# A change to a kernel

A Trainium2 kernel in raw Bass. Each change is traced through the code before it is run; then its result is given, and at the end why.

## The inputs

From the reference program:

~~~python
kernel_name = 'mk_adaln_d1_jaxref_r4_93bb07'
~~~

The reference program's inputs, by name, type and shape:

~~~text
L0_attn_x: float32 [4, 1024, 256]
L0_attn_Wq: float32 [256, 256]
L0_attn_Wk: float32 [256, 256]
L0_attn_Wv: float32 [256, 256]
L0_attn_Wo: float32 [256, 256]
L0_ffn_gate_w: float32 [16, 256]
L0_ffn_w_gate: float32 [16, 256, 128]
L0_ffn_w_up: float32 [16, 256, 128]
L0_ffn_w_down: float32 [16, 128, 256]
L0_ffn_ws_gate: float32 [256, 128]
L0_ffn_ws_up: float32 [256, 128]
L0_ffn_ws_down: float32 [128, 256]
L0_c: float32 [4, 256]
L0_wmod: float32 [256, 1536]
~~~

## The kernel

This version passes the check below. Parts that the changes do not touch are left out, as marked.

~~~python
from contextlib import ExitStack
import concourse.bass as bass
from concourse import mybir
ALU = mybir.AluOpType
ACT = mybir.ActivationFunctionType
AX = mybir.AxisListType
F32 = mybir.dt.float32
BF16 = mybir.dt.bfloat16
I32 = mybir.dt.int32
U32 = mybir.dt.uint32
ds = bass.ds
SP, PE = mybir.EngineType.SP, mybir.EngineType.PE
P = 128
MASKED = -1e30
EPS = 1e-5
SATURATED = 16.6355
UNROLL = 4
SPARE = 2 * UNROLL
def bass_adaln_attention_moe(nc, x, wq, wk, wv, wo, gate_w, w_gate, w_up, w_down, ws_gate, ws_up,
                             ws_down, cond, w_mod, out):
    B, T, D = x.shape
    NE, _, M = w_gate.shape
    H, SINKS, WINDOW = 16, 4, 128
    DH = D // H
    SCALE = DH ** -0.5
    TOPK, ROUTE_SCALE = 2, 2.5
    C = D // P
    HG = H * 32 // P
    TPB = T // P
    TILES = B * TPB
    GROUP = 4
    GPB = TPB // GROUP
    CAP = B * T // P + 1
    MAX_TILES = (B * T * TOPK - NE) // P + NE
    MAX_TILES += -MAX_TILES % UNROLL
    MIN_TILES = B * T * TOPK // P
    TABLE = MAX_TILES + UNROLL
    ROWS = (NE * CAP + SPARE) * P
    NB = B * SINKS
    DA = DH + 1
    DX = D + 2
    PAD = 2.0 ** 20
    NR = NE + 2 * M
    assert WINDOW == P and D == 2 * P and M == P and H * SINKS == 64
    with ExitStack() as ctx:
        def sb(name, shape, dt=F32):
            return ctx.enter_context(nc.sbuf_tensor(name, shape, dt))
        def sem(name):
            return ctx.enter_context(nc.semaphore(name))
        slots = nc.dram_tensor("slots", (ROWS, DX), F32, kind="Internal").ap()
        ys = nc.dram_tensor("ys", (TOPK * B * T + TABLE * P, D), F32, kind="Internal").ap()
        bank = [ctx.enter_context(nc.psum_tensor(f"bank{i}", [P, 512], F32)) for i in range(8)]
# ... lines 53 to 56 left out
        causal_b = sb("causal_b", [P, P], BF16)
        small_mask_b = sb("small_mask_b", [NB, B * H * SINKS], BF16)
        head_block = sb("head_block", [H * SINKS, H])
        quarter = sb("quarter", [P, 4])
        pick = sb("pick", [B, B, P])
        pick_rows = sb("pick_rows", [B, NB])
        expert_no = sb("expert_no", [P, NE])
        expert_row = sb("expert_row", [P, NE])
        minus_half = sb("minus_half", [P, 8])
# ... lines 66 to 68 left out
        h_sb = sb("h_sb", [P, TPB, DX])
        ht = sb("ht", [P, UNROLL, C, P])
        h_flat = h_sb[:].rearrange("p j d -> p (j d)")
        wq_in, wk_in = [h_flat[:, n * C * D:(n + 1) * C * D].rearrange("p (c d) -> p c d", c=C) for n in range(2)]
        gabs, gsign = [h_flat[0:B, (4 + 2 * n) * D:(6 + 2 * n) * D].rearrange("p (s d) -> p s d", s=2)
                       for n in range(2)]
        ht_flat = ht[:].rearrange("p k c n -> p (k c n)")
        sm_in, sm_xn = [ht_flat[0:2 * NB, n * D:(n + 1) * D] for n in range(2)]
        sm_q, sm_x1 = [ht_flat[0:NB, n * D:(n + 1) * D] for n in range(2, 4)]
        wq_pad = sb("wq_pad", [P, C, H * 32])
        wk_pad = sb("wk_pad", [P, C, H * 32])
        wv_sb = sb("wv_sb", [P, C, D])
        wo_sb = sb("wo_sb", [P, C, D])
        gate_in = sb("gate_in", [NE, D])
# ... lines 83 to 89 left out
        cond_t = sb("cond_t", [P, C, B])
        wmod_sb = sb("wmod_sb", [P, C, 6 * D])
        wmod_flat = wmod_sb[:].rearrange("p c n -> p (c n)")
        kt_flat = wmod_flat[:, 0:HG * 4 * P]
        kt_bd = kt_flat.rearrange("p (g i n) -> p g i n", g=HG, i=4)
        mod_col = sb("mod_col", [P, 2 * C * B])
        GA, SB_, CB, GB = range(4)
        NORMED = slice(0, 2), slice(2, TPB - 1), slice(TPB - 1, TPB)
        PT_BANK = 6, 6, 4, 6, 5
# ... lines 99 to 101 left out
        sm_mv = sb("sm_mv", [2 * NB, 2])
        sm_rstd = sb("sm_rstd", [2 * NB, 2])
        sm_h = sb("sm_h", [P, C, 2, B, SINKS])
        sm_q_t = sb("sm_q_t", [P, HG, NB])
        sink_kt = sb("sink_kt", [P, HG, 4, NB])
        sink_v = sb("sink_v", [H * SINKS, B * H * DA])
        sm_m = sb("sm_m", [NB, H])
        sm_p = sb("sm_p", [NB, B, H, SINKS])
# ... lines 110 to 116 left out
        at_rs = sb("at_rs", [P, 2])
        at_xn_sb = sb("at_xn_sb", [P, D])
        at_ht = sb("at_ht", [P, C, P])
        qt = sb("qt", [P, HG, P])
        v_aug = sb("v_aug", [P, H, DA])
        m_sink = sb("m_sink", [P, H])
        m_win = sb("m_win", [P, H])
        m_all = sb("m_all", [P, H])
        p_sink = sb("p_sink", [P, H, SINKS])
# ... lines 126 to 129 left out
        pt_win = sb("pt_win", [P, H, P])
# ... lines 131 to 182 left out
        QUAD = 4
        RING = NE * C * 2 * M // (QUAD * TOPK * D)
        got = w_gu[:].rearrange("p (t n d) -> p t n d", n=TOPK, d=D)
        names = """
        ld_cond ld_wmod ld_small ld_wqk ld_wv ld_ws ld_exp x_small pad_dmas
        const w_padded setup_t cond_ready mod_ps mod_rows mod_ready col_ps
        col_ready bc_ps bc_sb
        sm_veps sm_rs sm_xnr sm_chain sm_hr sm_proj sm_vps sm_kqr sm_vr sm_log sm_sub sm_exp sm_ptp sm_ptr
        sm_ops sm_or sm_otp sm_otr sm_out sm_done
        at_ch at_xn at_xnt at_h at_q at_k at_v at_qs at_ks at_kas at_vs at_log at_sub
        at_exp at_pt at_pts at_o at_on at_ot at_ots at_out at_x
        ln_ch ln_veps ln_rstd h_cent h_ready wsd_ready
        tr_ps tr_sb gu_ps tanh_ready act_ch act_ready aps_ready act_t_sb y_ps y_added lg_ready top_ch rt_ch masks rank_ps
# ... lines 196 to 198 left out
        S = {n: sem(n) for n in names}
# ... lines 200 to 206 left out
        def xcols(t):
            return xs[:, ds(t * D, D)]
        def mbc(b, kind, n=1):
            return mod_bc[:, ds(b * (4 * D) + kind * D, n * D)]
        class Chain:
            def __init__(self, eng, s, i=0, per=0, at=0):
                self.eng, self.s, self.i, self.per, self.n = eng, s, i, per, at
            def done(self, ins, alone=False):
                ins.then_inc(self.s, 1)
                self.n += 1
                wait = wait_apart if alone else type(self.eng).wait_ge
                wait(self.eng, self.s, self.i * self.per + self.n)
        def wait_apart(eng, s, value):
            eng.wait_ge(s, value)
            eng.sem_inc(S["waited_apart"], 1)
        def pad_experts(eng, engine, first):
            rows = nc.values_load_multi_w_load_instructions(
                misc[0:1, first:first + NE // 2], (engine,), min_val=0, max_val=ROWS - P,
                skip_runtime_bounds_check_because="a count of at most all tokens, on its expert's first row")[1]
            for row in rows:
                eng.dma_start(slots[ds(row, P), :], pads[:]).then_inc(S["pad_dmas"], 16)
        def tile_count(eng):
            last4 = eng.value_load(misc[0:1, NE:NE + 1], min_val=MIN_TILES // UNROLL - 1,
                                   max_val=MAX_TILES // UNROLL - 1)
            return last4, eng.snap(last4 + 1)
        def table(engine, first, n, top):
            return nc.values_load_multi_w_load_instructions(
                tab[0:1, ds(first, n)], (engine,), min_val=0, max_val=top,
                skip_runtime_bounds_check_because="the experts' numbers and tiles are clamped where the table is made")[1]
        block = ctx.enter_context(nc.Block())
        @block.sync
        def _(sp):
# ... lines 239 to 241 left out
                sp.dma_start(sm_in[b * SINKS:(b + 1) * SINKS, :], x[b, 0:SINKS, :]).then_inc(S["ld_small"], 16)
                late = x[b, T - P - SINKS:T - P, :]
                sp.dma_start(sm_in[NB + b * SINKS:NB + (b + 1) * SINKS, :], late).then_inc(S["ld_small"], 16)
            sp.dma_start(wq_in, chunks(wq)).then_inc(S["ld_wqk"], 16)
            sp.dma_start(wk_in, chunks(wk)).then_inc(S["ld_wqk"], 16)
            sp.dma_start(wv_sb[:], chunks(wv)).then_inc(S["ld_wv"], 16)
            sp.dma_start(wo_sb[:], chunks(wo)).then_inc(S["ld_wv"], 16)
            sp.dma_start(gate_in[:], gate_w).then_inc(S["ld_wqk"], 16)
            for b in range(B):
                dst = xs[:, b * TPB * D:(b + 1) * TPB * D].rearrange("p (j d) -> p j d", d=D)
                sp.dma_start(dst, x[b].rearrange("(j p) d -> p j d", p=P)).then_inc(ld_x[b], 16)
                if b == 0:
                    sp.dma_start(w_route[:, :, NE:NE + M], chunks(ws_gate)).then_inc(S["ld_ws"], 16)
# ... lines 255 to 280 left out
            def load(row, k):
                sp.dma_start(xt[:, k, :], slots[ds(row, P), :]).then_inc(xt_in[k], 16)
# ... lines 283 to 294 left out
            def load_rows(q):
                at = q % RING * QUAD
                sp.dma_start(got[:, at:at + QUAD, :, :],
                             ys[q * QUAD * TOPK * P:(q + 1) * QUAD * TOPK * P, :]
                             .rearrange("(t p n) d -> p t n d", t=QUAD, n=TOPK)).then_inc(got_in[q % RING], 16)
# ... lines 300 to 311 left out
        def _(pool):
            c = Chain(pool, S["const"])
            c.done(pool.memset(ident[:], 0.0))
            c.done(pool.affine_select(out=ident[:], in_=ident[:], pattern=[[-1, P]], compare_op=ALU.not_equal,
                                        fill=1.0, base=0, channel_multiplier=1))
            c.done(pool.memset(minus_half[:], -0.5))
            c.done(pool.memset(wq_pad[:], 0.0))
            c.done(pool.memset(wk_pad[:], 0.0))
            pool.wait_ge(S["sm_veps"], 1)
            pool.tensor_tensor(sm_rstd[:, 1:2], sm_rstd[:, 0:1], minus_half[0:2 * NB, 0:1], ALU.pow)\
                .then_inc(S["sm_rs"], 1)
            pool.wait_ge(S["ld_wqk"], 48)
            for src, dst in ((wq_in, wq_pad), (wk_in, wk_pad)):
                for k in range(C):
                    pool.tensor_copy(dst[:, k, :].rearrange("p (g i s) -> p i g s", i=4, s=32)[:, :, :, 0:DH],
                                     src[:, k, :].rearrange("p (i g s) -> p i g s", i=4, s=DH)).then_inc(S["w_padded"], 1)
            c.done(pool.memset(head_block[:], 1.0))
            c.done(pool.affine_select(out=head_block[:], in_=head_block[:], pattern=[[-SINKS, H]],
                                      compare_op=ALU.is_ge, fill=0.0, base=0, channel_multiplier=1))
            c.done(pool.affine_select(out=head_block[:], in_=head_block[:], pattern=[[SINKS, H]],
                                      compare_op=ALU.is_ge, fill=0.0, base=SINKS - 1, channel_multiplier=-1))
            c.done(pool.memset(quarter[:], 1.0))
            c.done(pool.affine_select(out=quarter[:], in_=quarter[:], pattern=[[-32, 4]],
                                      compare_op=ALU.is_ge, fill=0.0, base=0, channel_multiplier=1))
            c.done(pool.affine_select(out=quarter[:], in_=quarter[:], pattern=[[32, 4]],
                                      compare_op=ALU.is_ge, fill=0.0, base=31, channel_multiplier=-1))
            c.done(pool.tensor_copy(ident_b[:], ident[:]))
            c.done(pool.memset(small_mask_b[:], 0.0))
            c.done(pool.affine_select(out=small_mask_b[:], in_=small_mask_b[:],
                                      pattern=[[-SINKS, B], [0, H], [-1, SINKS]], compare_op=ALU.is_ge,
                                      fill=MASKED, base=0, channel_multiplier=1))
            c.done(pool.affine_select(out=small_mask_b[:], in_=small_mask_b[:],
                                      pattern=[[SINKS, B], [0, H], [0, SINKS]], compare_op=ALU.is_ge,
                                      fill=MASKED, base=SINKS - 1, channel_multiplier=-1))
            c.done(pool.memset(causal_b[:], 0.0))
            c.done(pool.affine_select(out=causal_b[:], in_=causal_b[:], pattern=[[-1, P]], compare_op=ALU.is_ge,
                                      fill=MASKED, base=0, channel_multiplier=1))
            c.done(pool.memset(pick[:], 0.0))
# ... lines 350 to 373 left out
            c.done(pool.iota(row_no[:], pattern=[[P, CAP - 1]], base=0, channel_multiplier=0,
                             allow_small_or_imprecise_dtypes=True))
            assert c.n == N_CONST
            pool.wait_ge(S["mod_ps"], 1)
            c.done(pool.memset(kt_flat, 0.0))
            pool.wait_ge(S["ld_ws"], 48)
            pool.wait_ge(S["bc_sb"], 2 * B)
            def rsqrt(b, n, r):
                pool.wait_ge(S["ln_veps"], b * 4 + n + 2)
                pool.tensor_tensor(rstd[:, r], veps[:, r], minus_half[:, r], ALU.pow).then_inc(S["ln_rstd"], 1)
            def scatter(j):
                for k in range(TOPK):
                    pool.indirect_dma_start(
                        out=slots, out_offset=bass.IndirectOffsetOnAxis(ap=slot_i[:, k, j:j + 1], axis=0),
                        in_=h_sb[:, j, :], in_offset=None).then_inc(scattered[j // 2], 16)
# ... lines 389 to 417 left out
            def put(t, k, u, n):
                wait_apart(pool, row_ready[k], n * 2)
                if u is not None:
                    wait_apart(pool, y_out[k], u * 16)
                pool.tensor_copy(row_i[:, k:k + 1], row_all[:, ds(t, 1)]).then_inc(S["row_copied"], 1)
                wait_apart(pool, ex_y_sb[k], n)
                wait_apart(pool, S["row_copied"], t + 1)
                pool.indirect_dma_start(out=ys, out_offset=bass.IndirectOffsetOnAxis(ap=row_i[:, k:k + 1], axis=0),
                                        in_=y_sb[:, k, :], in_offset=None).then_inc(y_out[k], 16)
# ... lines 427 to 437 left out
        def _(act):
# ... lines 439 to 459 left out
            def tanh(b, j):
                act.wait_ge(S["gu_ps"], b * TPB + j)
                act.activation(sg[:, (j - 1) % UNROLL, :], bank[1][:, NE:NE + M], ACT.Tanh, scale=0.5)\
                    .then_inc(S["tanh_ready"], 1)
            def act_copy(b, j):
                act.wait_ge(S["aps_ready"], b * TPB + j - 1)
                copy(act_t[:, (j - 2) % UNROLL, :], bank[2][:, 0:P]).then_inc(S["act_t_sb"], 1)
            def h_copy(b, j):
                act.wait_ge(S["tr_ps"], b * TPB + j + 1)
                copy(ht[:, j % UNROLL, :, :].rearrange("p c n -> p (c n)"), bank[0][:, 0:D]).then_inc(S["tr_sb"], 1)
            def at_exp(b, g):
                act.wait_ge(S["at_sub"], b * (HG + 1) + g + 1)
                p = p_win[:, 4 * g:4 * g + 4, :] if g < HG else p_sink[:]
                act.activation(p, p, ACT.Exp, scale=SCALE).then_inc(S["at_exp"], 1)
            def at_probs(b, g):
                act.wait_ge(S["at_pt"], b * (HG + 1) + g + 1)
                if g < HG:
                    copy(pt_win[:, 4 * g:4 * g + 4, :].rearrange("p h n -> p (h n)"), bank[PT_BANK[g]][:])\
                        .then_inc(S["at_pts"], 1)
                else:
                    copy(pt_sink[:], bank[PT_BANK[g]][0:H * SINKS, 0:P]).then_inc(S["at_pts"], 1)
            def batch(b, first=False):
# ... lines 482 to 484 left out
                h_copy(b, 0)
                tanh(b, 1)
                act.wait_ge(S["at_q"], b + 1)
                copy(qt[:].rearrange("p g n -> p (g n)"), bank[4][:]).then_inc(S["at_qs"], 1)
                act.wait_ge(S["at_k"], b + 1)
                for i in (2, 3):
                    r = slice(32 * i, 32 * i + 32)
                    copy(kt_bd[r, :, i, :], bank[5][r, :].rearrange("p (g n) -> p g n", g=HG)).then_inc(S["at_kas"], 1)
                if not first:
                    act_copy(b, 1)
                act.wait_ge(S["at_v"], b + 1)
                copy(v_aug[:, :, 0:DH], bank[6][:, 0:D].rearrange("p (h s) -> p h s", s=DH)).then_inc(S["at_vs"], 1)
                h_copy(b, 1)
                tanh(b, 2)
# ... lines 499 to 539 left out
            def ex_h(k, n):
                act.wait_ge(ex_tr_ps[k], n)
                copy(ht[:, k, :, :].rearrange("p c n -> p (c n)"), bank[k % 2][:, 0:D]).then_inc(ex_ht[k], 1)
            def ex_s(k, n):
                act.wait_ge(ex_gu_ps[k], n)
                act.activation(sg[:, k, :], bank[2 + k % 2][:, 0:M], ACT.Silu).then_inc(ex_silu[k], 1)
# ... lines 546 to 562 left out
        def _(pe):
            mm = nc.tensor.matmul
            def transpose(o, i):
                n = i.shape[0]
                return nc.tensor.transpose(o, i, ident[0:n, 0:n])
# ... lines 568 to 589 left out
            for k in range(C):
                last = transpose(bank[0][:, k * 2 * NB:(k + 1) * 2 * NB], sm_xn[:, k * P:(k + 1) * P])
            last.then_inc(S["setup_t"], 1)
            pe.wait_ge(S["sm_hr"], C * B)
            pe.wait_ge(S["w_padded"], 2 * C)
            pe.wait_ge(S["col_ready"], 3)
            for n, w in enumerate((wk_pad, wq_pad)):
                for g in range(HG):
                    o = (n * HG + g) * NB
                    for k in range(C):
                        last = mm(bank[1][:, o:o + NB], w[:, k, g * P:(g + 1) * P],
                                  sm_h[:, k, n, :, :].rearrange("p b i -> p (b i)"), start=(k == 0),
                                  stop=(k == C - 1))
            last.then_inc(S["sm_proj"], 1)
# ... lines 604 to 618 left out
            mm(bank[6][0:NB, 0:D], pick_rows[:], mod[:, 2 * D:3 * D], start=True, stop=True)\
                .then_inc(S["bc_ps"], 1)
            pe.wait_ge(S["bc_sb"], 2 * B)
            pe.wait_ge(S["sm_kqr"], 1 + HG)
            logits = bank[4][0:NB, 0:B * H * SINKS].rearrange("q (b h k) -> q b h k", b=B, h=H)
            mm(bank[4][0:NB, 0:B * H * SINKS], ident_b[0:NB, 0:NB], small_mask_b[:], start=True, stop=False,
               skip_group_check=True)
            for g in range(HG):
                last = mm(logits.rearrange("q b (i g) k -> q g i b k", g=HG)[:, g], sm_q_t[:, g, :],
                          sink_kt[:, g, :, :].rearrange("p i (b k) -> p i b k", b=B), start=False,
                          stop=(g == HG - 1), skip_group_check=True)
            last.then_inc(S["sm_log"], 1)
            pe.wait_ge(S["sm_exp"], 1)
            for b in range(B):
# ... lines 633 to 651 left out
            def at_tr(b):
                pe.wait_ge(S["at_xn"], b + 1)
                for k in range(C):
                    last = transpose(bank[7][:, k * P:(k + 1) * P], at_xn_sb[:, k * P:(k + 1) * P])
                last.then_inc(S["at_xnt"], 1)
            def at_qkv(b):
                pe.wait_ge(S["at_h"], b * C + C)
                for w, o, s in ((wq_pad, bank[4], "at_q"), (wk_pad, bank[5], "at_k")):
                    for g in range(HG):
                        for k in range(C):
                            last = mm(o[:, g * P:(g + 1) * P], w[:, k, g * P:(g + 1) * P], at_ht[:, k, :],
                                      start=(k == 0), stop=(k == C - 1))
                    last.then_inc(S[s], 1)
                for k in range(C):
                    last = mm(bank[6][:, 0:D], at_ht[:, k, :], wv_sb[:, k, :], start=(k == 0), stop=(k == C - 1))
                last.then_inc(S["at_v"], 1)
            def at_sinks(b):
                pe.wait_ge(S["at_qs"], b + 1)
                for g in range(HG):
                    last = mm(bank[7][:, g * 4 * SINKS:(g + 1) * 4 * SINKS], qt[:, g, :],
                              sink_kt[:, g, :, ds(b * SINKS, SINKS)], start=True, stop=True)
                last.then_inc(S["at_log"], 1)
            def at_logits(b, g):
                o = bank[4 + g % 2][:]
                if g >= 2:
                    pe.wait_ge(S["at_sub"], b * (HG + 1) + g - 1)
                mm(o, ident_b[:], causal_b[:].unsqueeze(1).to_broadcast([P, 4, P]), start=True, stop=False,
                   skip_group_check=True)
                mm(o, qt[:, g, :], kt_bd[:, g, :, :].rearrange("p i n -> p (i n)"), start=False, stop=True,
                   skip_group_check=True).then_inc(S["at_log"], 1)
            def at_probs_t(b, g):
                (wait_apart if g == HG else type(pe).wait_ge)(pe, S["at_exp"], b * (HG + 1) + g + 1)
                if g in (1, 3):
                    pe.wait_ge(S["at_pts"], b * (HG + 1) + (g + 1) // 2)
                if g == HG:
                    transpose(bank[PT_BANK[g]][0:H * SINKS, 0:P], p_sink[:].rearrange("q h k -> q (h k)"))\
                        .then_inc(S["at_pt"], 1)
                    return
                for i in range(4):
                    last = transpose(bank[PT_BANK[g]][:, i * P:(i + 1) * P], p_win[:, 4 * g + i, :])
                last.then_inc(S["at_pt"], 1)
            def at_values(b):
                wait_apart(pe, S["at_pts"], b * (HG + 1) + HG + 1)
                mm(bank[7][:, 0:H * DA], pt_sink[:], sink_v[:, ds(b * (H * DA), H * DA)], start=True, stop=False,
                   skip_group_check=True)
                for n in range(H):
                    h = 4 * (n % 4) + n // 4
                    last = mm(bank[7][:, h * DA:(h + 1) * DA], pt_win[:, n, :], v_aug[:, h, :], start=False,
                              stop=(n == H - 1), skip_group_check=True)
                last.then_inc(S["at_o"], 1)
            def at_out_t(b):
                pe.wait_ge(S["at_on"], b + 1)
                for k in range(C):
                    last = transpose(bank[6][:, k * P:(k + 1) * P],
                                     o_n[:].rearrange("q h s -> q (h s)")[:, k * P:(k + 1) * P])
                last.then_inc(S["at_ot"], 1)
            def at_project(b):
                pe.wait_ge(S["at_ots"], b + 1)
                for k in range(C):
                    last = mm(bank[5][:, 0:D], o_t[:, k, :], wo_sb[:, k, :], start=(k == 0), stop=(k == C - 1))
                last.then_inc(S["at_out"], 1)
            def tr(b, j):
                pe.wait_ge(S["h_ready"], b * TPB + j + 1)
                for k in range(C):
                    last = transpose(bank[0][:, k * P:(k + 1) * P], h_sb[:, j, k * P:(k + 1) * P])
                last.then_inc(S["tr_ps"], 1)
            def gate_up(b, j, first=False):
                pe.wait_ge(S["tr_sb"], b * TPB + j)
                if not first or j >= 2:
                    pe.wait_ge(S["act_ready"], b * TPB + j - 1)
                    pe.wait_ge(S["lg_ready"], b * TPB + j - 1)
                for k in range(C):
                    last = mm(bank[1][:, 0:NR], ht[:, (j - 1) % UNROLL, k, :], w_route[:, k, :],
                              start=(k == 0), stop=(k == C - 1))
                last.then_inc(S["gu_ps"], 1)
            def act_tr(b, j, first=False):
                pe.wait_ge(S["act_ready"], b * TPB + j - 1)
                if not first or j >= 3:
                    pe.wait_ge(S["act_t_sb"], b * TPB + j - 2)
                transpose(bank[2][:, 0:P], act_sb[:, (j - 2) % UNROLL, :]).then_inc(S["aps_ready"], 1)
            def down(b, j, first=False):
                pe.wait_ge(S["act_t_sb"], b * TPB + j - 2)
                if j == 3:
                    pe.wait_ge(S["wsd_ready"], b + 1)
                if not first or j >= 4:
                    pe.wait_ge(S["y_added"], b * TPB + j - 3)
                if j == 2 or j == GROUP + 2:
                    pe.wait_ge(S["rank_read"], b * GPB + j // GROUP)
                mm(bank[3][:, 0:D], act_t[:, (j - 3) % UNROLL, :], wsd_gated[:], start=True, stop=True)\
                    .then_inc(S["y_ps"], 1)
# ... lines 742 to 755 left out
            def batch(b, first=False):
                for j in range(TPB):
# ... lines 758 to 761 left out
                        at_qkv(b)
                    elif j == 2:
                        at_sinks(b)
                        pe.wait_ge(S["at_ks"], b * 2 + 2)
                        pe.wait_ge(S["at_kas"], b * 2 + 2)
                        at_logits(b, 0)
                        at_logits(b, 1)
                    elif j == 3:
                        at_logits(b, 2)
                        pe.wait_ge(S["at_vs"], b + 1)
                        at_probs_t(b, 0)
                    elif j == 4:
# ... lines 774 to 814 left out
            def ex_tr(k, n):
                pe.wait_ge(xt_in[k], n * 16)
                for c in range(C):
                    last = transpose(bank[k % 2][:, c * P:(c + 1) * P], xt[:, k, c * P:(c + 1) * P])
                last.then_inc(ex_tr_ps[k], 1)
            def ex_gu(k, e, n):
                pe.wait_ge(ex_ht[k], n)
                for c in range(C):
                    last = mm(bank[2 + k % 2][:, 0:2 * M], ht[:, k, c, :], w_gu[:, ds(e + c * NE * 2 * M, 2 * M)],
                              start=(c == 0), stop=(c == C - 1))
                last.then_inc(ex_gu_ps[k], 1)
            def ex_at(k, n):
                pe.wait_ge(ex_act_sb[k], n)
                transpose(bank[4 + k % 2][:, 0:P], act_sb[:, k, :]).then_inc(ex_at_ps[k], 1)
            def ex_dn(k, e, n):
                pe.wait_ge(ex_at_sb[k], n)
                mm(bank[6 + k % 2][:, 0:D], act_t[:, k, :], w_dn[:, ds(e, D)], start=True, stop=True)\
                    .then_inc(ex_y_ps[k], 1)
# ... lines 833 to 854 left out
        def _(dve):
# ... lines 856 to 860 left out
            v.tensor_scalar(sm_rstd[:, 0:1], sm_mv[:, 1:2], EPS, None, ALU.add).then_inc(S["sm_veps"], 1)
# ... lines 862 to 887 left out
                v.tensor_copy(mod[:, n * 2 * D:(n + 1) * 2 * D], bank[4 + n][0:B, :]).then_inc(S["mod_rows"], 1)
# ... lines 889 to 895 left out
            v.tensor_scalar(mod[:, 4 * D:5 * D], mod[:, 4 * D:5 * D], 1.0, None, ALU.add)\
                .then_inc(S["mod_ready"], 1)
            dve.wait_ge(S["sm_proj"], 1)
            dve.wait_ge(S["const"], N_CONST)
            v.tensor_copy(sm_q_t[:].rearrange("p g q -> p (g q)"), bank[1][:, HG * NB:2 * HG * NB])\
                .then_inc(S["sm_kqr"], 1)
            for g in range(HG):
                v.tensor_tensor(sink_kt[:, g, :, :],
                                bank[1][:, g * NB:(g + 1) * NB].unsqueeze(1).to_broadcast([P, 4, NB]),
                                quarter[:].unsqueeze(2).to_broadcast([P, 4, NB]), ALU.mult)\
                    .then_inc(S["sm_kqr"], 1)
            dve.wait_ge(S["sm_vps"], 1)
            dve.wait_ge(S["const"], N_CONST)
            sv = sink_v[:].rearrange("p (b h s) -> p b h s", b=B, h=H)
            for b in range(B):
# ... lines 911 to 935 left out
            dve.wait_ge(S["ld_ws"], 48)
            for b in range(B):
                dve.wait_ge(ld_x[b], 16)
            ls = bank[7][:, 0:H * SINKS].rearrange("q (n k) -> q n k", n=H)
            lws = [bank[4 + g % 2][:].rearrange("q (h k) -> q h k", h=4) for g in range(HG)]
            def at_norm(b, at):
                at.done(v.bn_stats(at_stats[:], xcols(b * TPB + TPB - 1)), alone=True)
                at.done(v.bn_aggr(at_mv[:], at_stats[:]))
                v.tensor_scalar(at_rs[:, 0:1], at_mv[:, 1:2], EPS, None, ALU.add).then_inc(S["ln_veps"], 1)
            def at_xn(b):
                dve.wait_ge(S["ln_rstd"], b * 4 + 1)
                v.tensor_scalar(at_xn_sb[:], xcols(b * TPB + TPB - 1), at_mv[:, 0:1], at_rs[:, 1:2], ALU.subtract,
                                ALU.mult).then_inc(S["at_xn"], 1)
            def at_modulate(b):
                dve.wait_ge(S["at_xnt"], b + 1)
                for k in range(C):
                    v.tensor_scalar(at_ht[:, k, :], bank[7][:, k * P:(k + 1) * P],
                                    mod_col[:, ds(b + (C + k) * B, 1)], mod_col[:, ds(b + k * B, 1)],
                                    ALU.mult, ALU.add).then_inc(S["at_h"], 1)
            def at_keys(b):
                dve.wait_ge(S["at_k"], b + 1)
                for i in (0, 1):
                    r = slice(32 * i, 32 * i + 32)
                    v.tensor_copy(kt_bd[r, :, i, :], bank[5][r, :].rearrange("p (g n) -> p g n", g=HG))\
                        .then_inc(S["at_ks"], 1)
            def at_sink_max(b, at):
                dve.wait_ge(S["at_log"], b * (HG + 1) + 1)
                at.done(v.tensor_reduce(m_sink[:], ls, AX.X, ALU.max))
            def at_less_max(b, g, at):
                dve.wait_ge(S["at_log"], b * (HG + 1) + g + 2)
                hs = slice(4 * g, 4 * g + 4)
                at.done(v.tensor_reduce(m_win[:, hs], lws[g], AX.X, ALU.max))
                at.done(v.tensor_tensor(m_all[:, hs], m_win[:, hs], m_sink[:, hs], ALU.max))
                v.tensor_tensor(p_win[:, hs, :], lws[g], m_all[:, hs].unsqueeze(2).to_broadcast([P, 4, P]),
                                ALU.subtract).then_inc(S["at_sub"], 1)
            def at_sinks_less_max(b):
                v.tensor_tensor(p_sink[:].rearrange("q (i g) k -> q g i k", g=HG),
                                bank[7][:, 0:H * SINKS].rearrange("q (g i k) -> q g i k", g=HG, i=4),
                                m_all[:].rearrange("q (g i) -> q g i", g=HG).unsqueeze(3)
                                .to_broadcast([P, HG, 4, SINKS]), ALU.subtract).then_inc(S["at_sub"], 1)
            def at_normalise(b, at):
                dve.wait_ge(S["at_o"], b + 1)
                ob = bank[7][:, 0:H * DA].rearrange("q (h s) -> q h s", h=H)
                at.done(v.reciprocal(rden[:], ob[:, :, DH]))
                v.tensor_tensor(o_n[:], ob[:, :, 0:DH], rden[:].unsqueeze(2).to_broadcast([P, H, DH]), ALU.mult)\
                    .then_inc(S["at_on"], 1)
            def at_add(b, at):
                dve.wait_ge(S["at_out"], b + 1)
                at.done(v.tensor_tensor(o_g[:], bank[5][:, 0:D], mbc(b, GA), ALU.mult))
                tail = xcols(b * TPB + TPB - 1)
                v.tensor_tensor(tail, tail, o_g[:], ALU.add).then_inc(S["at_x"], 1)
                assert at.n == AT_CH, at.n
            def norm_stats(b, n, ln):
                r = range(TPB)[NORMED[n]]
                for j in r:
                    v.bn_stats(st[:, j, :], xcols(b * TPB + j)).then_inc(S["ln_ch"], 1)
                    ln.n += 1
                wait_apart(dve, S["ln_ch"], b * (2 * TPB) + ln.n)
                for j in r:
                    v.bn_aggr(mv[:, j, :], st[:, j, :]).then_inc(S["ln_ch"], 1)
                    ln.n += 1
                dve.wait_ge(S["ln_ch"], b * (2 * TPB) + ln.n)
                v.tensor_scalar(veps[:, NORMED[n]], mv[:, NORMED[n], 1], EPS, None, ALU.add)\
                    .then_inc(S["ln_veps"], 1)
            def h_tile(b, j, first):
                dve.wait_ge(S["ln_rstd"], b * 4 + (2 if j < 2 else 3 if j < TPB - 1 else 4))
                v.scalar_tensor_tensor(centred[:, j % 2, :], xcols(b * TPB + j), mv[:, j, 0:1], mbc(b, CB),
                                       ALU.subtract, ALU.mult).then_inc(S["h_cent"], 1)
                if not first:
                    dve.wait_ge(scattered[j // 2], b * (2 * 16 * TOPK))
                wait_apart(dve, S["h_cent"], b * TPB + j + 1)
                v.scalar_tensor_tensor(h_sb[:, j, 0:D], centred[:, j % 2, :], rstd[:, j:j + 1], mbc(b, SB_),
                                       ALU.mult, ALU.add).then_inc(S["h_ready"], 1)
# ... lines 1009 to 1022 left out
            def add_y(b, j):
                dve.wait_ge(S["y_ps"], b * TPB + j - 2)
                x = xcols(b * TPB + j - 3)
                v.tensor_tensor(x, x, bank[3][:, 0:D], ALU.add).then_inc(S["y_added"], 1)
# ... lines 1027 to 1158 left out
            def ex_act(k, n):
                dve.wait_ge(ex_silu[k], n)
                v.tensor_tensor(act_sb[:, k, :], bank[2 + k % 2][:, M:2 * M], sg[:, k, :], ALU.mult)\
                    .then_inc(ex_act_sb[k], 1)
            def ex_at(k, n):
                dve.wait_ge(ex_at_ps[k], n)
                v.tensor_copy(act_t[:, k, :], bank[4 + k % 2][:, 0:P]).then_inc(ex_at_sb[k], 1)
            def ex_y(k, n, stored):
                dve.wait_ge(ex_y_ps[k], n)
                if stored is not None:
                    dve.wait_ge(y_out[k], stored * 16)
                v.tensor_copy(y_sb[:, k, :], bank[6 + k % 2][:, 0:D]).then_inc(ex_y_sb[k], 1)
            def rows(t, k, n):
                dve.wait_ge(xt_in[k], n * 16)
                v.scalar_tensor_tensor(row_f[:, k:k + 1], xt[:, k, D + 1:DX], tile_e[:, ds(t, 1)],
                                       xt[:, k, D:D + 1], ALU.not_equal, ALU.add).then_inc(row_ready[k], 1)
                wait_apart(dve, row_ready[k], n * 2 - 1)
                v.tensor_tensor(row_all[:, ds(t, 1)], row_f[:, k:k + 1], pad_row[:, ds(t, 1)], ALU.min)\
                    .then_inc(row_ready[k], 1)
# ... lines 1178 to 1195 left out
            for t in range(TILES):
                k = t % (RING * QUAD)
                dve.wait_ge(S["part_ready"], t + 1)
                v.scalar_tensor_tensor(got[:, k, 1, :], got[:, k, 1, :], w_tok[:, t + TILES:t + TILES + 1],
                                       got[:, k, 0, :], ALU.mult, ALU.add).then_inc(S["both_ready"], 1)
                dve.wait_ge(S["both_ready"], t + 1)
                v.tensor_tensor(got[:, k, 0, :], got[:, k, 1, :], mbc(t // TPB, GB), ALU.mult)\
                    .then_inc(S["gated_ready"], 1)
N_CONST = 35
AT_CH = 13
RT_CH = 11
_INS = ["L0_attn_x", "L0_attn_Wq", "L0_attn_Wk", "L0_attn_Wv", "L0_attn_Wo", "L0_ffn_gate_w", "L0_ffn_w_gate",
        "L0_ffn_w_up", "L0_ffn_w_down", "L0_ffn_ws_gate", "L0_ffn_ws_up", "L0_ffn_ws_down", "L0_c", "L0_wmod"]
_OUTS = [((4, 1024, 256), "float32")]
def kernel(**inputs):
# ... lines 1211 to 1216 left out
    for name in _INS:
        a = _np.ascontiguousarray(inputs[name])
        arrays[f"in_{name}_dram"] = a
        args.append(nc.dram_tensor(f"in_{name}_dram", a.shape, _mybir.dt.from_np(a.dtype), kind="ExternalInput").ap())
    for i, (shape, dtype) in enumerate(_OUTS):
        dt = _mybir.dt.from_np(_np.dtype(dtype))
        args.append(nc.dram_tensor(f"out_{i}_dram", shape, dt, kind="ExternalOutput").ap())
# ... lines 1224 to 1228 left out
~~~

## The check

Each version is built for the chip and then run in the instruction-level simulator with its race detector on. The run must end, and the outputs must be finite and agree with the reference within bounds. A version can fail by a data race, a semaphore race, a deadlock, NaN or inf, wrong values, a read of memory that it has not written, or a refusal by the build. The simulator fills memory that was never written with NaN and refuses most reads of bytes that still belong to an earlier tile.

## Change 1, to the kernel above

~~~diff
--- before.py
+++ after.py
@@ -25,7 +25,8 @@
     SCALE = DH ** -0.5
     TOPK, ROUTE_SCALE = 2, 2.5
     C = D // P
-    HG = H * 32 // P
+    CH = H // C
+    HG = H // 4
     TPB = T // P
     TILES = B * TPB
     GROUP = 4
@@ -57,7 +58,7 @@
         causal_b = sb("causal_b", [P, P], BF16)
         small_mask_b = sb("small_mask_b", [NB, B * H * SINKS], BF16)
         head_block = sb("head_block", [H * SINKS, H])
-        quarter = sb("quarter", [P, 4])
+        own_rows = sb("own_rows", [P, CH])
         pick = sb("pick", [B, B, P])
         pick_rows = sb("pick_rows", [B, NB])
         expert_no = sb("expert_no", [P, NE])
@@ -69,14 +70,13 @@
         h_sb = sb("h_sb", [P, TPB, DX])
         ht = sb("ht", [P, UNROLL, C, P])
         h_flat = h_sb[:].rearrange("p j d -> p (j d)")
-        wq_in, wk_in = [h_flat[:, n * C * D:(n + 1) * C * D].rearrange("p (c d) -> p c d", c=C) for n in range(2)]
         gabs, gsign = [h_flat[0:B, (4 + 2 * n) * D:(6 + 2 * n) * D].rearrange("p (s d) -> p s d", s=2)
                        for n in range(2)]
         ht_flat = ht[:].rearrange("p k c n -> p (k c n)")
         sm_in, sm_xn = [ht_flat[0:2 * NB, n * D:(n + 1) * D] for n in range(2)]
         sm_q, sm_x1 = [ht_flat[0:NB, n * D:(n + 1) * D] for n in range(2, 4)]
-        wq_pad = sb("wq_pad", [P, C, H * 32])
-        wk_pad = sb("wk_pad", [P, C, H * 32])
+        wq_sb = sb("wq_sb", [P, C, D])
+        wk_sb = sb("wk_sb", [P, C, D])
         wv_sb = sb("wv_sb", [P, C, D])
         wo_sb = sb("wo_sb", [P, C, D])
         gate_in = sb("gate_in", [NE, D])
@@ -90,8 +90,7 @@
         cond_t = sb("cond_t", [P, C, B])
         wmod_sb = sb("wmod_sb", [P, C, 6 * D])
         wmod_flat = wmod_sb[:].rearrange("p c n -> p (c n)")
-        kt_flat = wmod_flat[:, 0:HG * 4 * P]
-        kt_bd = kt_flat.rearrange("p (g i n) -> p g i n", g=HG, i=4)
+        kt_bd = wmod_flat[:, 0:H * P].rearrange("p (c i n) -> p c i n", c=C, i=CH)
         mod_col = sb("mod_col", [P, 2 * C * B])
         GA, SB_, CB, GB = range(4)
         NORMED = slice(0, 2), slice(2, TPB - 1), slice(TPB - 1, TPB)
@@ -102,8 +101,8 @@
         sm_mv = sb("sm_mv", [2 * NB, 2])
         sm_rstd = sb("sm_rstd", [2 * NB, 2])
         sm_h = sb("sm_h", [P, C, 2, B, SINKS])
-        sm_q_t = sb("sm_q_t", [P, HG, NB])
-        sink_kt = sb("sink_kt", [P, HG, 4, NB])
+        sm_q_t = sb("sm_q_t", [P, C, NB])
+        sink_kt = sb("sink_kt", [P, C, CH, NB])
         sink_v = sb("sink_v", [H * SINKS, B * H * DA])
         sm_m = sb("sm_m", [NB, H])
         sm_p = sb("sm_p", [NB, B, H, SINKS])
@@ -117,7 +116,7 @@
         at_rs = sb("at_rs", [P, 2])
         at_xn_sb = sb("at_xn_sb", [P, D])
         at_ht = sb("at_ht", [P, C, P])
-        qt = sb("qt", [P, HG, P])
+        qt = sb("qt", [P, C, P])
         v_aug = sb("v_aug", [P, H, DA])
         m_sink = sb("m_sink", [P, H])
         m_win = sb("m_win", [P, H])
@@ -185,11 +184,11 @@
         got = w_gu[:].rearrange("p (t n d) -> p t n d", n=TOPK, d=D)
         names = """
         ld_cond ld_wmod ld_small ld_wqk ld_wv ld_ws ld_exp x_small pad_dmas
-        const w_padded setup_t cond_ready mod_ps mod_rows mod_ready col_ps
+        const setup_t cond_ready mod_ps mod_rows mod_ready col_ps
         col_ready bc_ps bc_sb
         sm_veps sm_rs sm_xnr sm_chain sm_hr sm_proj sm_vps sm_kqr sm_vr sm_log sm_sub sm_exp sm_ptp sm_ptr
         sm_ops sm_or sm_otp sm_otr sm_out sm_done
-        at_ch at_xn at_xnt at_h at_q at_k at_v at_qs at_ks at_kas at_vs at_log at_sub
+        at_ch at_xn at_xnt at_h at_q at_k at_v at_qs at_ks at_vs at_log at_sub
         at_exp at_pt at_pts at_o at_on at_ot at_ots at_out at_x
         ln_ch ln_veps ln_rstd h_cent h_ready wsd_ready
         tr_ps tr_sb gu_ps tanh_ready act_ch act_ready aps_ready act_t_sb y_ps y_added lg_ready top_ch rt_ch masks rank_ps
@@ -242,8 +241,8 @@
                 sp.dma_start(sm_in[b * SINKS:(b + 1) * SINKS, :], x[b, 0:SINKS, :]).then_inc(S["ld_small"], 16)
                 late = x[b, T - P - SINKS:T - P, :]
                 sp.dma_start(sm_in[NB + b * SINKS:NB + (b + 1) * SINKS, :], late).then_inc(S["ld_small"], 16)
-            sp.dma_start(wq_in, chunks(wq)).then_inc(S["ld_wqk"], 16)
-            sp.dma_start(wk_in, chunks(wk)).then_inc(S["ld_wqk"], 16)
+            sp.dma_start(wq_sb[:], chunks(wq)).then_inc(S["ld_wqk"], 16)
+            sp.dma_start(wk_sb[:], chunks(wk)).then_inc(S["ld_wqk"], 16)
             sp.dma_start(wv_sb[:], chunks(wv)).then_inc(S["ld_wv"], 16)
             sp.dma_start(wo_sb[:], chunks(wo)).then_inc(S["ld_wv"], 16)
             sp.dma_start(gate_in[:], gate_w).then_inc(S["ld_wqk"], 16)
@@ -315,26 +314,16 @@
             c.done(pool.affine_select(out=ident[:], in_=ident[:], pattern=[[-1, P]], compare_op=ALU.not_equal,
                                         fill=1.0, base=0, channel_multiplier=1))
             c.done(pool.memset(minus_half[:], -0.5))
-            c.done(pool.memset(wq_pad[:], 0.0))
-            c.done(pool.memset(wk_pad[:], 0.0))
-            pool.wait_ge(S["sm_veps"], 1)
-            pool.tensor_tensor(sm_rstd[:, 1:2], sm_rstd[:, 0:1], minus_half[0:2 * NB, 0:1], ALU.pow)\
-                .then_inc(S["sm_rs"], 1)
-            pool.wait_ge(S["ld_wqk"], 48)
-            for src, dst in ((wq_in, wq_pad), (wk_in, wk_pad)):
-                for k in range(C):
-                    pool.tensor_copy(dst[:, k, :].rearrange("p (g i s) -> p i g s", i=4, s=32)[:, :, :, 0:DH],
-                                     src[:, k, :].rearrange("p (i g s) -> p i g s", i=4, s=DH)).then_inc(S["w_padded"], 1)
             c.done(pool.memset(head_block[:], 1.0))
             c.done(pool.affine_select(out=head_block[:], in_=head_block[:], pattern=[[-SINKS, H]],
                                       compare_op=ALU.is_ge, fill=0.0, base=0, channel_multiplier=1))
             c.done(pool.affine_select(out=head_block[:], in_=head_block[:], pattern=[[SINKS, H]],
                                       compare_op=ALU.is_ge, fill=0.0, base=SINKS - 1, channel_multiplier=-1))
-            c.done(pool.memset(quarter[:], 1.0))
-            c.done(pool.affine_select(out=quarter[:], in_=quarter[:], pattern=[[-32, 4]],
+            c.done(pool.memset(own_rows[:], 1.0))
+            c.done(pool.affine_select(out=own_rows[:], in_=own_rows[:], pattern=[[-DH, CH]],
                                       compare_op=ALU.is_ge, fill=0.0, base=0, channel_multiplier=1))
-            c.done(pool.affine_select(out=quarter[:], in_=quarter[:], pattern=[[32, 4]],
-                                      compare_op=ALU.is_ge, fill=0.0, base=31, channel_multiplier=-1))
+            c.done(pool.affine_select(out=own_rows[:], in_=own_rows[:], pattern=[[DH, CH]],
+                                      compare_op=ALU.is_ge, fill=0.0, base=DH - 1, channel_multiplier=-1))
             c.done(pool.tensor_copy(ident_b[:], ident[:]))
             c.done(pool.memset(small_mask_b[:], 0.0))
             c.done(pool.affine_select(out=small_mask_b[:], in_=small_mask_b[:],
@@ -343,6 +332,9 @@
             c.done(pool.affine_select(out=small_mask_b[:], in_=small_mask_b[:],
                                       pattern=[[SINKS, B], [0, H], [0, SINKS]], compare_op=ALU.is_ge,
                                       fill=MASKED, base=SINKS - 1, channel_multiplier=-1))
+            pool.wait_ge(S["sm_veps"], 1)
+            pool.tensor_tensor(sm_rstd[:, 1:2], sm_rstd[:, 0:1], minus_half[0:2 * NB, 0:1], ALU.pow)\
+                .then_inc(S["sm_rs"], 1)
             c.done(pool.memset(causal_b[:], 0.0))
             c.done(pool.affine_select(out=causal_b[:], in_=causal_b[:], pattern=[[-1, P]], compare_op=ALU.is_ge,
                                       fill=MASKED, base=0, channel_multiplier=1))
@@ -374,8 +366,6 @@
             c.done(pool.iota(row_no[:], pattern=[[P, CAP - 1]], base=0, channel_multiplier=0,
                              allow_small_or_imprecise_dtypes=True))
             assert c.n == N_CONST
-            pool.wait_ge(S["mod_ps"], 1)
-            c.done(pool.memset(kt_flat, 0.0))
             pool.wait_ge(S["ld_ws"], 48)
             pool.wait_ge(S["bc_sb"], 2 * B)
             def rsqrt(b, n, r):
@@ -485,11 +475,7 @@
                 h_copy(b, 0)
                 tanh(b, 1)
                 act.wait_ge(S["at_q"], b + 1)
-                copy(qt[:].rearrange("p g n -> p (g n)"), bank[4][:]).then_inc(S["at_qs"], 1)
-                act.wait_ge(S["at_k"], b + 1)
-                for i in (2, 3):
-                    r = slice(32 * i, 32 * i + 32)
-                    copy(kt_bd[r, :, i, :], bank[5][r, :].rearrange("p (g n) -> p g n", g=HG)).then_inc(S["at_kas"], 1)
+                copy(qt[:].rearrange("p c n -> p (c n)"), bank[4][:, 0:D]).then_inc(S["at_qs"], 1)
                 if not first:
                     act_copy(b, 1)
                 act.wait_ge(S["at_v"], b + 1)
@@ -591,13 +577,12 @@
                 last = transpose(bank[0][:, k * 2 * NB:(k + 1) * 2 * NB], sm_xn[:, k * P:(k + 1) * P])
             last.then_inc(S["setup_t"], 1)
             pe.wait_ge(S["sm_hr"], C * B)
-            pe.wait_ge(S["w_padded"], 2 * C)
             pe.wait_ge(S["col_ready"], 3)
-            for n, w in enumerate((wk_pad, wq_pad)):
-                for g in range(HG):
-                    o = (n * HG + g) * NB
+            for n, w in enumerate((wk_sb, wq_sb)):
+                for c in range(C):
+                    o = (n * C + c) * NB
                     for k in range(C):
-                        last = mm(bank[1][:, o:o + NB], w[:, k, g * P:(g + 1) * P],
+                        last = mm(bank[1][:, o:o + NB], w[:, k, c * P:(c + 1) * P],
                                   sm_h[:, k, n, :, :].rearrange("p b i -> p (b i)"), start=(k == 0),
                                   stop=(k == C - 1))
             last.then_inc(S["sm_proj"], 1)
@@ -619,14 +604,14 @@
             mm(bank[6][0:NB, 0:D], pick_rows[:], mod[:, 2 * D:3 * D], start=True, stop=True)\
                 .then_inc(S["bc_ps"], 1)
             pe.wait_ge(S["bc_sb"], 2 * B)
-            pe.wait_ge(S["sm_kqr"], 1 + HG)
+            pe.wait_ge(S["sm_kqr"], 1 + C)
             logits = bank[4][0:NB, 0:B * H * SINKS].rearrange("q (b h k) -> q b h k", b=B, h=H)
             mm(bank[4][0:NB, 0:B * H * SINKS], ident_b[0:NB, 0:NB], small_mask_b[:], start=True, stop=False,
                skip_group_check=True)
-            for g in range(HG):
-                last = mm(logits.rearrange("q b (i g) k -> q g i b k", g=HG)[:, g], sm_q_t[:, g, :],
-                          sink_kt[:, g, :, :].rearrange("p i (b k) -> p i b k", b=B), start=False,
-                          stop=(g == HG - 1), skip_group_check=True)
+            for c in range(C):
+                last = mm(logits.rearrange("q b (c i) k -> q c i b k", c=C)[:, c], sm_q_t[:, c, :],
+                          sink_kt[:, c, :, :].rearrange("p i (b k) -> p i b k", b=B), start=False,
+                          stop=(c == C - 1), skip_group_check=True)
             last.then_inc(S["sm_log"], 1)
             pe.wait_ge(S["sm_exp"], 1)
             for b in range(B):
@@ -656,10 +641,10 @@
                 last.then_inc(S["at_xnt"], 1)
             def at_qkv(b):
                 pe.wait_ge(S["at_h"], b * C + C)
-                for w, o, s in ((wq_pad, bank[4], "at_q"), (wk_pad, bank[5], "at_k")):
-                    for g in range(HG):
+                for w, o, s in ((wq_sb, bank[4], "at_q"), (wk_sb, bank[5], "at_k")):
+                    for c in range(C):
                         for k in range(C):
-                            last = mm(o[:, g * P:(g + 1) * P], w[:, k, g * P:(g + 1) * P], at_ht[:, k, :],
+                            last = mm(o[:, c * P:(c + 1) * P], w[:, k, c * P:(c + 1) * P], at_ht[:, k, :],
                                       start=(k == 0), stop=(k == C - 1))
                     last.then_inc(S[s], 1)
                 for k in range(C):
@@ -667,17 +652,20 @@
                 last.then_inc(S["at_v"], 1)
             def at_sinks(b):
                 pe.wait_ge(S["at_qs"], b + 1)
-                for g in range(HG):
-                    last = mm(bank[7][:, g * 4 * SINKS:(g + 1) * 4 * SINKS], qt[:, g, :],
-                              sink_kt[:, g, :, ds(b * SINKS, SINKS)], start=True, stop=True)
+                for c in range(C):
+                    last = mm(bank[7][:, c * CH * SINKS:(c + 1) * CH * SINKS], qt[:, c, :],
+                              sink_kt[:, c, :, ds(b * SINKS, SINKS)], start=True, stop=True)
                 last.then_inc(S["at_log"], 1)
             def at_logits(b, g):
                 o = bank[4 + g % 2][:]
                 if g >= 2:
                     pe.wait_ge(S["at_sub"], b * (HG + 1) + g - 1)
+                if g < 2:
+                    pe.wait_ge(S["at_ks"], b * C + g + 1)
                 mm(o, ident_b[:], causal_b[:].unsqueeze(1).to_broadcast([P, 4, P]), start=True, stop=False,
                    skip_group_check=True)
-                mm(o, qt[:, g, :], kt_bd[:, g, :, :].rearrange("p i n -> p (i n)"), start=False, stop=True,
+                c, i = divmod(4 * g, CH)
+                mm(o, qt[:, c, :], kt_bd[:, c, i:i + 4, :].rearrange("p i n -> p (i n)"), start=False, stop=True,
                    skip_group_check=True).then_inc(S["at_log"], 1)
             def at_probs_t(b, g):
                 (wait_apart if g == HG else type(pe).wait_ge)(pe, S["at_exp"], b * (HG + 1) + g + 1)
@@ -694,10 +682,9 @@
                 wait_apart(pe, S["at_pts"], b * (HG + 1) + HG + 1)
                 mm(bank[7][:, 0:H * DA], pt_sink[:], sink_v[:, ds(b * (H * DA), H * DA)], start=True, stop=False,
                    skip_group_check=True)
-                for n in range(H):
-                    h = 4 * (n % 4) + n // 4
-                    last = mm(bank[7][:, h * DA:(h + 1) * DA], pt_win[:, n, :], v_aug[:, h, :], start=False,
-                              stop=(n == H - 1), skip_group_check=True)
+                for h in range(H):
+                    last = mm(bank[7][:, h * DA:(h + 1) * DA], pt_win[:, h, :], v_aug[:, h, :], start=False,
+                              stop=(h == H - 1), skip_group_check=True)
                 last.then_inc(S["at_o"], 1)
             def at_out_t(b):
                 pe.wait_ge(S["at_on"], b + 1)
@@ -762,8 +749,6 @@
                         at_qkv(b)
                     elif j == 2:
                         at_sinks(b)
-                        pe.wait_ge(S["at_ks"], b * 2 + 2)
-                        pe.wait_ge(S["at_kas"], b * 2 + 2)
                         at_logits(b, 0)
                         at_logits(b, 1)
                     elif j == 3:
@@ -897,12 +882,12 @@
                 .then_inc(S["mod_ready"], 1)
             dve.wait_ge(S["sm_proj"], 1)
             dve.wait_ge(S["const"], N_CONST)
-            v.tensor_copy(sm_q_t[:].rearrange("p g q -> p (g q)"), bank[1][:, HG * NB:2 * HG * NB])\
+            v.tensor_copy(sm_q_t[:].rearrange("p c q -> p (c q)"), bank[1][:, C * NB:2 * C * NB])\
                 .then_inc(S["sm_kqr"], 1)
-            for g in range(HG):
-                v.tensor_tensor(sink_kt[:, g, :, :],
-                                bank[1][:, g * NB:(g + 1) * NB].unsqueeze(1).to_broadcast([P, 4, NB]),
-                                quarter[:].unsqueeze(2).to_broadcast([P, 4, NB]), ALU.mult)\
+            for c in range(C):
+                v.tensor_tensor(sink_kt[:, c, :, :],
+                                bank[1][:, c * NB:(c + 1) * NB].unsqueeze(1).to_broadcast([P, CH, NB]),
+                                own_rows[:].unsqueeze(2).to_broadcast([P, CH, NB]), ALU.mult)\
                     .then_inc(S["sm_kqr"], 1)
             dve.wait_ge(S["sm_vps"], 1)
             dve.wait_ge(S["const"], N_CONST)
@@ -936,7 +921,7 @@
             dve.wait_ge(S["ld_ws"], 48)
             for b in range(B):
                 dve.wait_ge(ld_x[b], 16)
-            ls = bank[7][:, 0:H * SINKS].rearrange("q (n k) -> q n k", n=H)
+            ls = bank[7][:, 0:H * SINKS].rearrange("q (h k) -> q h k", h=H)
             lws = [bank[4 + g % 2][:].rearrange("q (h k) -> q h k", h=4) for g in range(HG)]
             def at_norm(b, at):
                 at.done(v.bn_stats(at_stats[:], xcols(b * TPB + TPB - 1)), alone=True)
@@ -954,9 +939,10 @@
                                     ALU.mult, ALU.add).then_inc(S["at_h"], 1)
             def at_keys(b):
                 dve.wait_ge(S["at_k"], b + 1)
-                for i in (0, 1):
-                    r = slice(32 * i, 32 * i + 32)
-                    v.tensor_copy(kt_bd[r, :, i, :], bank[5][r, :].rearrange("p (g n) -> p g n", g=HG))\
+                for c in range(C):
+                    v.tensor_tensor(kt_bd[:, c, :, :],
+                                    bank[5][:, c * P:(c + 1) * P].unsqueeze(1).to_broadcast([P, CH, P]),
+                                    own_rows[:].unsqueeze(2).to_broadcast([P, CH, P]), ALU.mult)\
                         .then_inc(S["at_ks"], 1)
             def at_sink_max(b, at):
                 dve.wait_ge(S["at_log"], b * (HG + 1) + 1)
@@ -969,10 +955,8 @@
                 v.tensor_tensor(p_win[:, hs, :], lws[g], m_all[:, hs].unsqueeze(2).to_broadcast([P, 4, P]),
                                 ALU.subtract).then_inc(S["at_sub"], 1)
             def at_sinks_less_max(b):
-                v.tensor_tensor(p_sink[:].rearrange("q (i g) k -> q g i k", g=HG),
-                                bank[7][:, 0:H * SINKS].rearrange("q (g i k) -> q g i k", g=HG, i=4),
-                                m_all[:].rearrange("q (g i) -> q g i", g=HG).unsqueeze(3)
-                                .to_broadcast([P, HG, 4, SINKS]), ALU.subtract).then_inc(S["at_sub"], 1)
+                v.tensor_tensor(p_sink[:], ls, m_all[:].unsqueeze(2).to_broadcast([P, H, SINKS]), ALU.subtract)\
+                    .then_inc(S["at_sub"], 1)
             def at_normalise(b, at):
                 dve.wait_ge(S["at_o"], b + 1)
                 ob = bank[7][:, 0:H * DA].rearrange("q (h s) -> q h s", h=H)
@@ -1201,7 +1185,7 @@
                 dve.wait_ge(S["both_ready"], t + 1)
                 v.tensor_tensor(got[:, k, 0, :], got[:, k, 1, :], mbc(t // TPB, GB), ALU.mult)\
                     .then_inc(S["gated_ready"], 1)
-N_CONST = 35
+N_CONST = 33
 AT_CH = 13
 RT_CH = 11
 _INS = ["L0_attn_x", "L0_attn_Wq", "L0_attn_Wk", "L0_attn_Wv", "L0_attn_Wo", "L0_ffn_gate_w", "L0_ffn_w_gate",
~~~

### Trace

1. Hunks in order.
- Constants: `CH = H // C` = 8; `HG = H // 4` = 4 (formerly 16*32/128 = 4).
- `quarter` [128,4] becomes `own_rows` [128,8].
- `wq_in`/`wk_in` (views of `h_sb`) go; `wq_pad`/`wk_pad` become `wq_sb`/`wk_sb` [128,2,256].
- `kt_bd` is now [128,2,8,128] in `wmod_sb`; `kt_flat` goes.
- `sm_q_t`, `sink_kt` and `qt` get C = 2 chunks.
- Semaphores `w_padded` and `at_kas` go.
- SP loads straight into the weights.
- Pool: padding, its `ld_wqk` wait and the `kt_flat` memset go; the `sm_rs` pow moves later.
- ACT: shorter `qt` copy, no key copies.
- PE: projections by chunk in banks 1, 4, 5; new `at_ks` waits; heads in natural order.
- DVE: masked key writes, natural-order sink subtraction.
- `N_CONST` 35 to 33.

2. Constants count. Before the assert, two `c.done` memsets go (`wq_pad`, `wk_pad`), and the `own_rows` trio replaces the `quarter` trio: 35 − 2 = 33. The `kt_flat` memset came after `assert c.n == N_CONST`, so it was never counted.

3. The mask. The first select keeps p − 16i ≥ 0, the second 15 + 16i − p ≥ 0. Column 0 is one on rows 0–15, column 7 on rows 112–127. Row p belongs to exactly one i = p//16, the head 8c + i of chunk c, since weight column c*128 + p is head (c*128 + p)//16. DVE passes `dve.wait_ge(S["const"], N_CONST)` before its first use of `own_rows`.

4. Moved pow. Does it deadlock or read early? Pool waits `sm_veps` ≥ 1 and reads `minus_half`, finished at its own `c.done`. The printed DVE increment of `sm_veps` precedes DVE's printed waits on `N_CONST`, so the later position closes no cycle there. The DVE lines ahead of that increment are left out.

5. Weight loads. `wq_sb` and `wk_sb` are DMA-written with `ld_wqk`, three DMAs to 48. The old chain to PE was Pool's `ld_wqk` ≥ 48, then `w_padded` ≥ 4. Both are gone. The printed PE waits before the projection are `sm_hr` ≥ 8 and `col_ready` ≥ 3. Neither names the load. Does another PE wait cover it? `gate_in` uses the same `ld_wqk`, and Pool's removed block never touched it, so its consumer may have had its own ordering with the load. With D on its free axis, it needs a transpose to meet `w_route`, whose rows are chunks of D. The PE setup before the projection is left out (568–589), as is 604–618. A wait in the former would cover this read; one only in the latter would come too late. The Trainium skill states that only the full completion count means DMA data has landed, so issue order cannot stand in. This stays the main open point: the printed lines show neither the wait nor its absence.

6. Small projection. K chunks go to bank 1 columns 0–15 and 16–31, Q to 32–47 and 48–63. DVE copies `C * NB:2 * C * NB` = 32:64 to `sm_q_t`, and masks 0:32 into `sink_kt`. Increments of `sm_kqr`: 1 + 2, matching PE's wait `1 + C` = 3. In logits, `(c i)` gives head 8c + i, with output dims i,b,k = 8,4,4 matching rhs 8,4,4. The mask matmul alone has start=True, so both chunks accumulate.

7. Batch projection. Each of banks 4 and 5 holds two 128-column outputs. Chunk 0 finishes k = 0,1 before chunk 1's start clears accumulate bits; data stays. ACT waits `at_q` ≥ b + 1 and copies 256 columns into `qt` of 2*128. `at_sinks` waits `at_qs`, before any logits write to bank 4.

8. Keys, b = 0. DVE waits `at_k` ≥ 1, then writes c = 0 and c = 1, each [128,8,128], from one PSUM operand and one SBUF operand; that is legal on VectorE. Every element of `kt_bd` is written, zeros included, so the lost memset leaves no hole. Extent 16*128 = 2048 of 3072 columns. Could the modulation matmuls still read `wmod_sb`? PE matmuls complete in program order by the Trainium skill's TensorE page, and `at_k` comes from a later matmul.

9. New wait `b * C + g + 1`. For b = 0: g = 0 needs 1, so chunk 0 exists; it writes bank 4, which DVE is not reading. g = 1 needs 2, so both reads of bank 5 are over before PE writes it. g = 2,3 use chunk 1, covered by that wait. For b = 3 the values are 7 and 8, the total being 8. Only DVE increments, in order.
Does the next batch overwrite `kt_bd` too early? DVE waits `at_k` for b + 1, after the previous logits on PE. ACT's key writers are gone, so dropping `at_kas` loses nothing.

10. Head order. `divmod(4*g, 8)` gives (0,0), (0,4), (1,0), (1,4): heads 4g..4g+3, 512 columns. Sinks land at (8c + i)*4, so `ls`, `m_sink`, `m_all` and `p_sink` share natural order. `pt_win[:, h]` meets `v_aug[:, h]`, and the transposes use 4g + i. The values agree; the old permutation is gone at both ends.

11. `at_sub` counts. `at_logits` g = 2 still waits b*5 + 1, the read of bank 4 by g = 0; g = 3 waits b*5 + 2. `at_sinks_less_max` still adds one increment. ACT loses only its `at_k` wait, and still waits `at_v` before reading bank 6. No new cycle appears among these waits. `batch` is partly left out, but its printed `at_ks` wait moves into `at_logits`.

12. Space shrinks: weights fall from 4096 to 2048 bytes per partition each, and `sink_kt` is 2*8*16, as 4*4*16 was. Removing the views of `h_sb` also removes a load there, and no printed reader relied on those bytes.

13. Weighing. Layout, counts and bank reuse close. The riskiest new access is PE's direct read of `wk_sb`, closed if a wait on `ld_wqk` reaches PE before it, directly or through another engine, as one in PE's setup for the gate transpose would. If nothing orders it, it would be a data race. The riskiest printed reuse, bank 5 at g = 1, is closed by `pe.wait_ge(S["at_ks"], b * C + g + 1)`. A pass is the likelier forecast, with a race on the weight load next.

Verdict before the run: it passes the check (chance of passing: 70 in 100).

### Result

The version passed the check.

## Why change 1 passed

A near version failed with a data race:

~~~text
PsumBankConflict: PSUM bank conflict (core 0): PE WRITE(bank5) and the earlier DVE READ(bank5) both use PSUM bank 5, partitions 0-31, and nothing orders them: the earlier instruction is DVE instruction #75 and engine PE is only synchronized with DVE instructions through #74.
Prior Instruction I-2134 : DVE TensorTensor out=[dt.float32@wmod_sb_set+1024:[[3072, 128], [1, 1024]]] in=[dt.float32@bank5_set+128:[[512, 128], [0, 8], [1, 128]], dt.float32@own_rows_set:[[8, 128], [1, 8], [0, 128]]] op=AluOpType.mult  update:S[at_ks]++1
[cut]
~~~

From that version to this one:

~~~diff
--- before.py
+++ after.py
@@ -661,8 +661,9 @@
                 if g >= 2:
                     pe.wait_ge(S["at_sub"], b * (HG + 1) + g - 1)
+                if g < 2:
+                    pe.wait_ge(S["at_ks"], b * C + g + 1)
                 mm(o, ident_b[:], causal_b[:].unsqueeze(1).to_broadcast([P, 4, P]), start=True, stop=False,
                    skip_group_check=True)
                 c, i = divmod(4 * g, CH)
-                pe.wait_ge(S["at_ks"], b * C + c + 1)
                 mm(o, qt[:, c, :], kt_bd[:, c, i:i + 4, :].rearrange("p i n -> p (i n)"), start=False, stop=True,
                    skip_group_check=True).then_inc(S["at_log"], 1)
~~~

The change could most easily have broken at PSUM bank 5. `at_keys` reads K from bank 5 with two DVE instructions, one per chunk, each adding 1 to `at_ks`. `at_logits` for g = 1 overwrites the same bank, starting with its causal-mask matmul. The rule, from the PSUM skill page, is that a PE write and a VectorE read of one bank and quadrant must be ordered. The old kernel waited for both `at_ks` and `at_kas` in `batch` before its first `at_logits` call.

The passing version has `pe.wait_ge(S["at_ks"], b * C + g + 1)` ahead of the mask matmul. For b = 0, g = 1 that is 2, so both chunk reads are finished.

The near version put its wait after the mask matmul and used `b * C + c + 1`. Since c is 0 for g = 0 and for g = 1, both ask only for 1. The message names that pair: a PE write of bank 5 against the DVE read `bank5_set+128`, writing `wmod_sb_set+1024`, which is chunk 1. PE was synchronized "through #74", and the read is #75.

The later pieces g = 2 and g = 3 need chunk 1, and the wait for 2 already covers it.

On a chip. No chip run of this version is shown, and a pass in the simulator leaves that open.

The trace in hindsight. Step 9 decided it: g = 1 "needs 2, so both reads of bank 5 are over". The near version's message confirms exactly this pair. Recounted: 35 − 2 = 33, `at_ks` 7 and 8 for b = 3, and `at_sub` b*5 + 1 and b*5 + 2 all hold. Step 5 rested on left-out lines and on a guess about the gate transpose. The pass settles, for the simulator, that the load of `wk_sb` and `wq_sb` is ordered before the projection; which line orders it is not printed.

To carry over. When a PSUM read is split into several instructions with one semaphore increment each, check that the first matmul rewriting that bank, a mask matmul included, comes after a wait counting every read of the bank, not only the chunk its operands need.
